# Constant filler matmuls added to the tensor-engine step of the attention and routing pipeline

A Trainium2 kernel in raw Bass, reviewed for correctness before it was run.

## The reference

~~~python
import numpy as np
import jax
import jax.numpy as jnp
def _softmax(x, axis=-1):
    return jax.nn.softmax(x, axis=axis)
def _gelu(x):
    return jax.nn.gelu(x, approximate=True)
def _silu(x):
    return jax.nn.silu(x)
def _sigmoid(x):
    return jax.nn.sigmoid(x)
def _layernorm(x, axis=-1, eps=1e-05):
    m = jnp.mean(x, axis=axis, keepdims=True)
    v = jnp.var(x, axis=axis, keepdims=True)
    return (x - m) / jnp.sqrt(v + eps)
def _scatter_add(tgt, idx, src, axis=0):
    return tgt.at[idx].add(src)
def _segment_sum(src, seg, n):
    return jax.ops.segment_sum(src, seg, n)
kernel_name = 'mk_rec_standalone_d1_rec_r8_3a41ec'
def setup_inputs(seed: int=0):
    np.random.seed(seed)
    _w = jnp.asarray
    def _rec_inputs():
        import jax
        import jax.numpy as jnp
        _rk = jax.random.key(seed)
        r_x = -0.000392918 + 0.999932 * jax.random.normal(jax.random.fold_in(_rk, 1), (512, 32, 128), jnp.float32)
        r_noise = 0.000227908 + 0.99994 * jax.random.normal(jax.random.fold_in(_rk, 2), (512, 32, 8), jnp.float32)
        return (r_x, r_noise)
    r_x, r_noise = _rec_inputs()
    def _L0_rec_setup():
        import jax, jax.numpy as jnp
        import numpy as np
        NEG_INF = -1e+30
        def _layer_norm(x, w, b, eps=1e-05):
            mu = jnp.mean(x, axis=-1, keepdims=True)
            var = jnp.mean(jnp.square(x - mu), axis=-1, keepdims=True)
            return (x - mu) * jax.lax.rsqrt(var + eps) * w + b
        key = jax.random.key(seed)
        ks = jax.random.split(key, 24)
        B, T, C = (512, 32, 128)
        H, hs = (4, 32)
        E, K = (8, 2)
        Hf = 4 * C
        s = 0.02
        inp = {'x': jax.random.normal(ks[0], (B, T, C), jnp.float32), 'noise': jax.random.normal(ks[1], (B, T, E), jnp.float32), 'ln1_w': jnp.ones((C,), jnp.float32), 'ln1_b': jnp.zeros((C,), jnp.float32), 'ln2_w': jnp.ones((C,), jnp.float32), 'ln2_b': jnp.zeros((C,), jnp.float32), 'Wq': s * jax.random.normal(ks[2], (H, C, hs), jnp.float32), 'Wk': s * jax.random.normal(ks[3], (H, C, hs), jnp.float32), 'Wv': s * jax.random.normal(ks[4], (H, C, hs), jnp.float32), 'Wo': s * jax.random.normal(ks[5], (C, C), jnp.float32), 'bo': jnp.zeros((C,), jnp.float32), 'Wr': s * jax.random.normal(ks[6], (C, E), jnp.float32), 'br': jnp.zeros((E,), jnp.float32), 'Wn': s * jax.random.normal(ks[7], (C, E), jnp.float32), 'bn': jnp.zeros((E,), jnp.float32), 'Wsk': s * jax.random.normal(ks[8], (C, 1), jnp.float32), 'bsk': jnp.zeros((1,), jnp.float32), 'W1': s * jax.random.normal(ks[9], (E, C, Hf), jnp.float32), 'b1': jnp.zeros((E, Hf), jnp.float32), 'W2': s * jax.random.normal(ks[10], (E, Hf, C), jnp.float32), 'b2': jnp.zeros((E, C), jnp.float32), 'top_k': K}
        return inp
    _L0_rec_all = _L0_rec_setup()
    _L0_rec_in = {k: v for k, v in _L0_rec_all.items() if k in ('ln1_w', 'ln1_b', 'ln2_w', 'ln2_b', 'Wq', 'Wk', 'Wv', 'Wo', 'bo', 'Wr', 'br', 'Wn', 'bn', 'Wsk', 'bsk', 'W1', 'b1', 'W2', 'b2')}
    del _L0_rec_all
    return {'r_x': r_x, 'r_noise': r_noise, 'L0_rec_ln1_w': _L0_rec_in['ln1_w'], 'L0_rec_ln1_b': _L0_rec_in['ln1_b'], 'L0_rec_ln2_w': _L0_rec_in['ln2_w'], 'L0_rec_ln2_b': _L0_rec_in['ln2_b'], 'L0_rec_Wq': _L0_rec_in['Wq'], 'L0_rec_Wk': _L0_rec_in['Wk'], 'L0_rec_Wv': _L0_rec_in['Wv'], 'L0_rec_Wo': _L0_rec_in['Wo'], 'L0_rec_bo': _L0_rec_in['bo'], 'L0_rec_Wr': _L0_rec_in['Wr'], 'L0_rec_br': _L0_rec_in['br'], 'L0_rec_Wn': _L0_rec_in['Wn'], 'L0_rec_bn': _L0_rec_in['bn'], 'L0_rec_Wsk': _L0_rec_in['Wsk'], 'L0_rec_bsk': _L0_rec_in['bsk'], 'L0_rec_W1': _L0_rec_in['W1'], 'L0_rec_b1': _L0_rec_in['b1'], 'L0_rec_W2': _L0_rec_in['W2'], 'L0_rec_b2': _L0_rec_in['b2']}
def reference(r_x, r_noise, L0_rec_ln1_w, L0_rec_ln1_b, L0_rec_ln2_w, L0_rec_ln2_b, L0_rec_Wq, L0_rec_Wk, L0_rec_Wv, L0_rec_Wo, L0_rec_bo, L0_rec_Wr, L0_rec_br, L0_rec_Wn, L0_rec_bn, L0_rec_Wsk, L0_rec_bsk, L0_rec_W1, L0_rec_b1, L0_rec_W2, L0_rec_b2):
    import jax
    import jax.numpy as jnp
    def _L0_rec_ref(x, noise, ln1_w, ln1_b, ln2_w, ln2_b, Wq, Wk, Wv, Wo, bo, Wr, br, Wn, bn, Wsk, bsk, W1, b1, W2, b2, top_k):
        import jax, jax.numpy as jnp
        import numpy as np
        NEG_INF = -1e+30
        def _layer_norm(x, w, b, eps=1e-05):
            mu = jnp.mean(x, axis=-1, keepdims=True)
            var = jnp.mean(jnp.square(x - mu), axis=-1, keepdims=True)
            return (x - mu) * jax.lax.rsqrt(var + eps) * w + b
        B, T, C = x.shape
        E = Wr.shape[-1]
        h = _layer_norm(x, ln1_w, ln1_b)
        q = jnp.einsum('btc,hcs->bhts', h, Wq)
        k = jnp.einsum('btc,hcs->bhts', h, Wk)
        v = jnp.einsum('btc,hcs->bhts', h, Wv)
        scale = float(C) ** (-0.5)
        wei = jnp.einsum('bhts,bhus->bhtu', q, k) * scale
        causal = jnp.tril(jnp.ones((T, T), bool))
        wei = jnp.where(causal, wei, NEG_INF)
        wei = jax.nn.softmax(wei, axis=-1)
        attn = jnp.einsum('bhtu,bhus->bhts', wei, v)
        attn = attn.transpose(0, 2, 1, 3).reshape(B, T, C)
        x = x + attn @ Wo + bo
        nx = _layer_norm(x, ln2_w, ln2_b)
        logits = nx @ Wr + br
        noise_logits = nx @ Wn + bn
        noisy = logits + noise * jax.nn.softplus(noise_logits)
        _, idx = jax.lax.top_k(noisy, top_k)
        topmask = jax.nn.one_hot(idx, E, dtype=bool).any(axis=-2)
        router_out = jax.nn.softmax(jnp.where(topmask, noisy, NEG_INF), axis=-1)
        skip_prob = jax.nn.sigmoid(nx @ Wsk + bsk)[..., 0]
        non_skip = skip_prob <= 0.5
        expert_out = jnp.zeros_like(nx)
        for e in range(E):
            fe = jax.nn.relu(nx @ W1[e] + b1[e]) @ W2[e] + b2[e]
            expert_out = expert_out + router_out[..., e:e + 1] * fe
        final = jnp.where(non_skip[..., None], x + expert_out, x)
        return final
    y = _L0_rec_ref(r_x, r_noise, L0_rec_ln1_w, L0_rec_ln1_b, L0_rec_ln2_w, L0_rec_ln2_b, L0_rec_Wq, L0_rec_Wk, L0_rec_Wv, L0_rec_Wo, L0_rec_bo, L0_rec_Wr, L0_rec_br, L0_rec_Wn, L0_rec_bn, L0_rec_Wsk, L0_rec_bsk, L0_rec_W1, L0_rec_b1, L0_rec_W2, L0_rec_b2, 2)
    return y
_drawn_inputs = setup_inputs
def setup_inputs(seed=0):
    import zlib
    import numpy as np
    out = dict(_drawn_inputs(seed))
    spreads = {'L0_rec_ln1_w': (1.0, 0.6),
     'L0_rec_ln1_b': (0.0, 0.8),
     'L0_rec_ln2_w': (1.0, 0.594),
     'L0_rec_ln2_b': (0.0, 0.517),
     'L0_rec_bo': (0.0, 0.1),
     'L0_rec_br': (0.0, 0.41),
     'L0_rec_bn': (0.0, 0.588),
     'L0_rec_b1': (0.0, 0.538),
     'L0_rec_b2': (0.0, 0.1)}
    factors = {'L0_rec_Wq': 8.0,
     'L0_rec_Wk': 8.0,
     'L0_rec_Wv': 2.706,
     'L0_rec_Wo': 2.752,
     'L0_rec_Wn': 3.513}
    for name, (base, spread) in spreads.items():
        noise = np.random.default_rng([zlib.crc32(name.encode()), seed]).standard_normal(out[name].shape)
        drawn = base * np.exp(spread * noise) if base else spread * noise
        out[name] = jnp.asarray(drawn.astype(out[name].dtype))
    for name, factor in factors.items():
        out[name] = (out[name] * factor).astype(out[name].dtype)
    return out
~~~

## The kernel before

This version passed the check below.

Parts that the change does not touch are left out, as marked.

~~~python
from contextlib import ExitStack
import concourse.bass as bass
from concourse import mybir
ALU = mybir.AluOpType
ACT = mybir.ActivationFunctionType
AX = mybir.AxisListType
F32 = mybir.dt.float32
F32R = mybir.dt.float32r
BF16 = mybir.dt.bfloat16
U32 = mybir.dt.uint32
P = 128
EPS = 1e-5
NEG = -1e30
def wait(eng, sem, value):
    if not (isinstance(value, int) and value <= 0):
        eng.wait_ge(sem, value)
def build(nc, x, noise, ln1_w, ln1_b, ln2_w, ln2_b, Wq, Wk, Wv, Wo, bo, Wr, br, Wn, bn, Wsk, bsk,
          W1, b1, W2, b2, out):
    B, T, C = x.shape
    H, _, HS = Wq.shape
    E, _, HF = W1.shape
    K = 2
    N = B * T
    J = 4
    G = J * P
    NG = N // G
    NB = P // T
    CH = HF // P
    MG = K * N // G + E
    ER = N + G
    RW = 132
    LW = 96
    NL = 2 * E + 1
    FAR = 1 << 24
    BLANKS = 5
    SCALE = float(C) ** -0.5
    assert C == P and HS == 32 and T == 32 and H * HS == C and NG % 4 == 0 and MG % 4 == 0
    xt = x.rearrange("b t c -> (b t) c").rearrange("(n p) c -> p n c", p=P)
    noise_t = noise.rearrange("b t e -> (b t) e").rearrange("(n p) e -> p n e", p=P)
    out_t = out.rearrange("b t c -> (b t) c").rearrange("(n p) c -> p n c", p=P)
    rows = nc.dram_tensor("expert_rows", [E * ER + BLANKS * G, RW], F32, kind="Internal").ap()
    results = nc.dram_tensor("expert_results", [K * N, C], F32, kind="Internal").ap()
    results_t = results.rearrange("(k n p) c -> p k n c", k=K, p=P)
    wsplit1 = nc.dram_tensor("split_weights1", [E * P, 2 * HF + CH], F32, kind="Internal").ap()
    wsplit2 = nc.dram_tensor("split_weights2", [E * P, 2 * HF + 1], F32, kind="Internal").ap()
    ctx = ExitStack()
    with ctx:
        def sb(name, shape, dt=F32):
            return ctx.enter_context(nc.sbuf_tensor(name, shape, dt))
        def sem(name):
            return ctx.enter_context(nc.semaphore(name))
        ident = sb("ident", [P, P])
        before = sb("before", [P, P], BF16)
        ones = sb("ones", [P, P], BF16)
        zeros = sb("zeros", [P, P])
        causal = sb("causal", [P, T])
        in_batch = sb("in_batch", [P, NB, T])
        expert_no = sb("expert_no", [P, E])
        wq = sb("wq", [C, H, HS])
        wk = sb("wk", [C, H, HS])
        wv = sb("wv", [C, H, HS])
        wo = sb("wo", [C, C])
        wrouter = sb("wrouter", [C, LW])
        brouter = sb("brouter", [P, NL])
        wq_parts = sb("wq_parts", [C, 2, C], F32R)
        wk_parts = sb("wk_parts", [C, 2, C], F32R)
        bo_rest = sb("bo_rest", [3, 3, C])
        bo_part = sb("bo_part", [3, 3, C], BF16)
        bo_own = sb("bo_own", [3, C])
        bo_rows = sb("bo_rows", [3, J, C], BF16)
        norm1 = sb("norm1", [C, 2])
        norm2 = sb("norm2", [C, 2])
        one = sb("one", [P, 1])
        xres = sb("xres", [P, N // P, C])
        noise_sb = sb("noise_sb", [P, N // P, E])
        gates = sb("gates", [P, N // P, K])
        keep = sb("keep", [P, N // P])
        gdiff = sb("gdiff", [P, N // P])
        gexp = sb("gexp", [P, N // P])
        gden = sb("gden", [P, N // P])
        gfirst = sb("gfirst", [P, N // P])
        gsecond = sb("gsecond", [P, N // P])
        fill = sb("fill", [P, E])
        stats = sb("stats", [P, 2, J, 6])
        moments = sb("moments", [P, 2, J, 2])
        var_eps = sb("var_eps", [P, 2, J])
        log_var = sb("log_var", [P, 2, J])
        rstd0 = sb("rstd0", [P, 2, J])
        newt_a = sb("newt_a", [P, 2, J])
        newt_b = sb("newt_b", [P, 2, J])
        rstd = sb("rstd", [P, 2, J])
        shift = sb("shift", [P, 2, J])
        z1 = sb("z1", [P, 2, J, C])
        z2 = sb("z2", [P, 2, J, C])
        hT = sb("hT", [C, G])
        qT = sb("qT", [C, G])
        kT = sb("kT", [C, G])
        v_sb = sb("v_sb", [P, 2, J, C])
        sc = sb("sc", [P, H, J, T])
        sc_m = sb("sc_m", [P, H, J, T])
        smax = sb("smax", [P, H, J])
        probs = sb("probs", [P, H, J, T])
        psum_row = sb("psum_row", [P, H, J])
        prec = sb("prec", [P, H, J])
        pn = sb("pn", [P, H, J, T])
        pT = sb("pT", [P, 2, H, J, T])
        oT = sb("oT", [C, J, NB, T])
        nT = sb("nT", [C, G])
        logit = sb("logit", [P, J, NL])
        nabs = sb("nabs", [P, J, E])
        nexp = sb("nexp", [P, J, E])
        nlog = sb("nlog", [P, J, E])
        spl = sb("spl", [P, J, E])
        nsp = sb("nsp", [P, J, E])
        noisy = sb("noisy", [P, J, E])
        top = sb("top", [P, J, 8])
        top_i = sb("top_i", [P, J, 8], U32)
        top_f = sb("top_f", [P, K, J])
        far = sb("far", [P, J])
        row_sum = sb("row_sum", [P, K * J])
        hot = sb("hot", [P, K, J, E])
        hot_any = sb("hot_any", [P, J, E], BF16)
        rowno = sb("rowno", [P, J, E])
        rowhot = sb("rowhot", [P, K * J, E])
# ... lines 125 to 170 left out
        ps = ctx.enter_context(nc.psum_tensor("ps", [P, 8, 512], F32))
# ... lines 172 to 215 left out
        s_p_norm = sem("p_norm")
        s_pT_made = sem("pT_made")
        s_o_made = sem("o_made")
        s_oT_made = sem("oT_made")
        s_wo_made = sem("wo_made")
        s_x1_made = sem("x1_made")
        s_z2T_made = sem("z2T_made")
        s_nT_made = sem("nT_made")
        s_logits_made = sem("logits_made")
        s_route = sem("route")
        s_noise_exp = sem("noise_exp")
        s_noise_log = sem("noise_log")
        s_rank_made = sem("rank_made")
        s_pay_word = sem("pay_word")
        s_token_next = sem("token_next")
        s_pay_made = sem("pay_made")
        s_word_made = sem("word_made")
        s_sent0 = sem("sent0")
        s_sent1 = sem("sent1")
        s_table = sem("table")
        s_gate_exp = sem("gate_exp")
        s_gate = sem("gate")
        s_pads_out = sem("pads_out")
        s_zeros_set = sem("zeros_set")
        s_results_zeroed = sem("results_zeroed")
        s_e_in0 = sem("e_in0")
        s_e_in1 = sem("e_in1")
        s_e_in2 = sem("e_in2")
        s_e_in3 = sem("e_in3")
        s_w1_in0 = sem("w1_in0")
        s_w1_in1 = sem("w1_in1")
        s_w1_in2 = sem("w1_in2")
        s_w1_in3 = sem("w1_in3")
        s_w2_in0 = sem("w2_in0")
        s_w2_in1 = sem("w2_in1")
        s_w2_in2 = sem("w2_in2")
        s_w2_in3 = sem("w2_in3")
        s_words_kept = sem("words_kept")
        s_xgT_made = sem("xgT_made")
        s_x32_made = sem("x32_made")
        s_x_hi = sem("x_hi")
        s_x_lo = sem("x_lo")
        s_h_made = sem("h_made")
        s_h32_made = sem("h32_made")
        s_h_hi = sem("h_hi")
        s_h_lo = sem("h_lo")
        s_y_part = sem("y_part")
        s_yT_made = sem("yT_made")
        s_yrow_made = sem("yrow_made")
        s_yrow_copied = sem("yrow_copied")
        s_res_out0 = sem("res_out0")
        s_res_out1 = sem("res_out1")
        s_res_out2 = sem("res_out2")
        s_res_out3 = sem("res_out3")
        s_f_in0 = sem("f_in0")
        s_f_in1 = sem("f_in1")
        s_f_in2 = sem("f_in2")
        s_f_in3 = sem("f_in3")
        s_f_half = sem("f_half")
        s_f_made = sem("f_made")
        s_f_out0 = sem("f_out0")
        s_f_out1 = sem("f_out1")
        x_in, sent = [s_x_in0, s_x_in1], [s_sent0, s_sent1]
        w1_in, w2_in = [s_w1_in0, s_w1_in1, s_w1_in2, s_w1_in3], [s_w2_in0, s_w2_in1, s_w2_in2, s_w2_in3]
        e_in = [s_e_in0, s_e_in1, s_e_in2, s_e_in3]
        res_out = [s_res_out0, s_res_out1, s_res_out2, s_res_out3]
        f_in, f_out = [s_f_in0, s_f_in1, s_f_in2, s_f_in3], [s_f_out0, s_f_out1]
        Y_BANKS = (4, 7)
        NORM = 7
        ROUTE = 18
        SENT = 16 * K * J
        CONSTS = 16 * 11
        BO_SPLIT = 9
        TABLE = 17
        pay_u = pay[:].bitcast(U32)
        blank_u = blank[:].bitcast(U32)
        def pair(n, par, per):
            if isinstance(n, int):
                return (n // 2) * per
            return n * (per // 2) - par * (per // 2)
        def quad(n, slot, per):
            if isinstance(n, int):
                return (n // 4) * per
            return n * (per // 4) - slot * (per // 4)
        def blocks(eng, body):
            eng.wait_ge(s_table, TABLE)
            used = eng.value_load(blocks_more[0:1, 0:1], min_val=0, max_val=MG - 4) + 4
            for i in range(4):
                body(i, i)
            with eng.Fori(4, MG - 3, 4) as i:
                with eng.If(i < used):
                    for d in range(4):
                        body(i + d, d)
            return used
        def tiles(a, n):
            return a[:, bass.ds(n * J, J), :]
        def tile(a, n, j):
            return a[:, bass.ds(n * J + j, 1), :]
        def pipeline(eng, step):
            for t in range(-2, 5):
                step(t, t % 2)
            with eng.Fori(5, NG - 4, 2) as t:
                step(t, 1)
                step(t + 1, 0)
            for t in range(NG - 3, NG + 3):
                step(t, t % 2)
        def apart(eng, *waits):
            known = [(q, v if isinstance(v, int) else eng.to_reg(v)) for q, v in waits]
            if not all(isinstance(v, int) for _, v in known):
                eng.wait_ge(s_pool_consts, 1)
            for q, v in known:
                wait(eng, q, v)
        def live(n):
            return not isinstance(n, int) or 0 <= n < NG
        def has(i):
            return not isinstance(i, int) or i >= 0
        def upto(n):
            return min(n, NG) if isinstance(n, int) else n
        block = ctx.enter_context(nc.Block())
        @block.sync
        def _(sp):
            def load_x(n, par):
                apart(sp, (s_z1, n - 1))
                sp.dma_start(tiles(xres, n), xt[:, bass.ds(n * J, J), :]).then_inc(x_in[par], 16)
            def zero_results(n):
                sp.dma_start(results[bass.ds(n * K * G, K * G), :].rearrange("(p r) c -> p r c", p=P),
                             zeros[:].unsqueeze(1).to_broadcast([P, K * J, C])).then_inc(s_results_zeroed, 16)
            load_x(0, 0)
            load_x(1, 1)
            sp.dma_start(norm1[:, 0:1], ln1_w.unsqueeze(1)).then_inc(s_consts_in, 16)
            sp.dma_start(norm1[:, 1:2], ln1_b.unsqueeze(1)).then_inc(s_consts_in, 16)
            sp.dma_start(norm2[:, 0:1], ln2_w.unsqueeze(1)).then_inc(s_consts_in, 16)
            sp.dma_start(norm2[:, 1:2], ln2_b.unsqueeze(1)).then_inc(s_consts_in, 16)
            sp.dma_start(wq[:], Wq.rearrange("h c s -> c h s")).then_inc(s_consts_in, 16)
            sp.dma_start(wk[:], Wk.rearrange("h c s -> c h s")).then_inc(s_consts_in, 16)
            sp.dma_start(wv[:], Wv.rearrange("h c s -> c h s")).then_inc(s_consts_in, 16)
            sp.dma_start(wo[:], Wo).then_inc(s_consts_in, 16)
# ... lines 353 to 379 left out
            sp.wait_ge(s_blank_word, 1)
            for e in range(BLANKS):
                sp.dma_start(rows[E * ER + e * G:E * ER + (e + 1) * G, :].rearrange("(p j) c -> p j c", j=J),
                             blank[:]).then_inc(s_blank_out, 16)
            sp.wait_ge(s_table, TABLE)
            for e in range(E):
                first = sp.value_load(fill_u[0:1, e:e + 1], min_val=0, max_val=E * ER - G)
                sp.dma_start(rows[bass.ds(first, G), :].rearrange("(p j) c -> p j c", j=J),
                             blank[:]).then_inc(s_pads_out, 16)
            sp.wait_ge(s_blank_out, 16 * BLANKS)
            sp.wait_ge(s_pads_out, 16 * E)
            sp.wait_ge(s_bias_out, 32)
            sp.wait_ge(s_cut_out, 32 * E)
            for q in sent:
                sp.wait_ge(q, SENT * NG // 2)
            def load_block(i, slot):
                row = sp.value_load(rows_at[0:1, bass.ds(i, 1)], min_val=0, max_val=E * ER + (BLANKS - 1) * G)
                at = sp.value_load(weights_at[0:1, bass.ds(i, 1)], min_val=0, max_val=(E - 1) * P)
                apart(sp, (s_x32_made, i - 3),
                          (s_words_kept, i - 3))
                sp.dma_start(xg[slot], rows[bass.ds(row, G), :].rearrange("(p j) c -> p j c", j=J)
                             ).then_inc(e_in[slot], 16)
                apart(sp, (s_yT_made, i - 3))
                sp.dma_start(w1x[:, slot].bitcast(F32), wsplit1[bass.ds(at, P), :]).then_inc(w1_in[slot], 16)
                sp.dma_start(w2x[:, slot].bitcast(F32), wsplit2[bass.ds(at, P), :]).then_inc(w2_in[slot], 16)
            load_block(0, 0)
            used = blocks(sp, lambda i, slot: load_block(i + 1, (slot + 1) % 4))
            apart(sp, *[(q, used * (16 * J // 4)) for q in res_out])
            def load_results(n, slot):
                apart(sp, (s_f_made, n - 3))
                for k in range(K):
                    sp.dma_start(yin[slot][:, k], results_t[:, k, bass.ds(n * J, J), :]).then_inc(f_in[slot], 16)
            for n in range(4):
                load_results(n, n)
            with sp.Fori(4, NG - 3, 4) as n:
                for d in range(4):
                    load_results(n + d, d)
        @block.tensor
        def _(pe):
            def transposes(to, of, ready):
                for j in range(J):
                    m = nc.tensor.transpose(to[:, j * P:(j + 1) * P], of[:, j], ident[:])
                m.then_inc(ready, 1)
            def step(t, par):
                odd = 1 - par
                def scores(j):
                    if not live(t):
                        return
                    for b in range(NB):
                        for h in range(H):
                            at = slice(j * P + b * T, j * P + (b + 1) * T)
                            m = nc.tensor.matmul(ps[b * T:(b + 1) * T, h, j * T:(j + 1) * T],
                                                 qT[h * HS:(h + 1) * HS, at], kT[h * HS:(h + 1) * HS, at],
                                                 start=True, stop=True,
                                                 tile_position=(h * HS, b * T))
                    if j == J - 1:
                        m.then_inc(s_s_made, 1)
                def values(j):
                    if not live(t - 1):
                        return
                    for h in range(H):
                        for b in range(NB):
                            m = nc.tensor.matmul(ps[h * HS:(h + 1) * HS, b, P + j * T:P + (j + 1) * T],
                                                 v_sb[b * T:(b + 1) * T, odd, j, h * HS:(h + 1) * HS],
                                                 pT[b * T:(b + 1) * T, odd, h, j, :], start=True, stop=True,
                                                 tile_position=(b * T, h * HS))
                    if j == J - 1:
                        m.then_inc(s_o_made, 1)
                def projection(bank, parts):
                    nc.tensor.matmul(ps[:, bank, :], parts[:, 0], hT_hi, start=True, stop=False)
                    nc.tensor.matmul(ps[:, bank, :], parts[:, 1], hT_hi, start=False, stop=False)
                    return nc.tensor.matmul(ps[:, bank, :], parts[:, 0], hT_lo, start=False, stop=True)
                if live(t):
                    apart(pe, (s_k_copied, t + 1),
                              (s_oT_made, t - 1),
                              (s_s_masked, t))
                scores(0)
                n = t - 3
                if live(n):
                    pe.wait_ge(s_nT_made, n + 1)
                    wait(pe, s_route, n * ROUTE)
                    for j in range(J):
                        m = nc.tensor.matmul(ps[:, 7, j * LW:(j + 1) * LW], nT[:, j * P:(j + 1) * P], wrouter[:],
                                             start=True, stop=True)
                    m.then_inc(s_logits_made, 1)
                n = t + 1
                if live(n):
                    pe.wait_ge(s_z1, n + 1)
                    wait(pe, s_x1_made, n - 2)
                    transposes(ps[:, 4, :], z1[:, odd], s_z1T_made)
                scores(1)
                scores(2)
                if live(n):
                    pe.wait_ge(s_hT_made, n + 1)
                    wait(pe, s_v_copied, n)
                    for j in range(J):
                        m = nc.tensor.matmul(ps[:, 5, j * P:(j + 1) * P], hT[:, j * P:(j + 1) * P],
                                             wv[:].rearrange("c h s -> c (h s)"), start=True, stop=True)
                    m.then_inc(s_v_made, 1)
                scores(3)
                if live(n):
                    pe.wait_ge(s_hT_lo, n + 1)
                    projection(4, wq_parts).then_inc(s_q_made, 1)
                    wait(pe, s_nT_made, n - 3)
                    projection(6, wk_parts).then_inc(s_k_made, 1)
                if live(t - 1):
                    apart(pe, (s_pT_made, t),
                              (s_s_masked, upto(t + 1)))
                values(0)
                values(1)
                n = t - 2
                if live(n):
                    pe.wait_ge(s_z2, n + 1)
                    wait(pe, s_k_copied, upto(n + 4))
                    transposes(ps[:, 6, :], z2[:, par], s_z2T_made)
                values(2)
                values(3)
                n = t - 3
                if live(n):
                    pe.wait_ge(s_route, n * ROUTE + 12)
                    wait(pe, s_route, n * ROUTE)
                    for j in range(J):
                        rank = ps[:, 7, 384 + j * E:384 + (j + 1) * E]
                        nc.tensor.matmul(rank, before[:], hot_any[:, j, :], start=True, stop=(j == 0))
                        for i in range(j):
                            nc.tensor.matmul(rank, ones[:], hot_any[:, i, :], start=False, stop=(i == j - 1))
                    for j in range(J):
                        m = nc.tensor.matmul(ps[:, 7, 416:416 + E], ones[:], hot_any[:, j, :],
                                             start=(j == 0), stop=(j == J - 1))
                    m.then_inc(s_rank_made, 1)
                n = t - 1
                if live(n):
                    pe.wait_ge(s_oT_made, n + 1)
                    wait(pe, s_q_copied, upto(n + 3))
                    nc.tensor.matmul(ps[:, 4, :], ones[0:3, :], bo_rows[:].rearrange("p j c -> p (j c)"),
                                     start=True, stop=False)
                    for j in range(J):
                        m = nc.tensor.matmul(ps[:, 4, j * P:(j + 1) * P], oT[:, j].rearrange("c b t -> c (b t)"),
                                             wo[:], start=False, stop=(j == J - 1))
                    m.then_inc(s_wo_made, 1)
            pe.wait_ge(s_pool_consts, 1)
            pe.wait_ge(s_consts_in, CONSTS)
            pe.wait_ge(s_qk_parts, 4)
            pe.wait_ge(s_bo_split, BO_SPLIT)
            pipeline(nc.tensor, step)
            def rows_in(i, slot):
                pe.wait_ge(e_in[slot], quad(i, slot, 16) + 16)
                wait(pe, s_x32_made, i)
                transposes(ps[:, 5, :], xg[slot][:, :, 0:C], s_xgT_made)
            def rows_out(i):
                wait(pe, s_yT_made, i + 1)
                wait(pe, s_yrow_copied, i)
                transposes(ps[:, 6, :], yT[:].rearrange("c (j p) -> c j p", j=J), s_yrow_made)
            def first_layer(i, slot, c):
                par = slot % 2
                w_hi = w1x[:, slot, c * P:(c + 1) * P]
                w_lo = w1x[:, slot, HF + c * P:HF + (c + 1) * P]
                if c == 0:
                    pe.wait_ge(s_x_lo, i + 1)
                    pe.wait_ge(w1_in[slot], quad(i, slot, 16) + 16)
                wait(pe, s_h_hi, (i - 1) * CH + c + 1)
                nc.tensor.matmul(ps[:, c, :], w_hi, xhi[:, par], start=True, stop=False)
                nc.tensor.matmul(ps[:, c, :], w_hi, xlo[:, par], start=False, stop=False)
                nc.tensor.matmul(ps[:, c, :], w_lo, xhi[:, par], start=False, stop=True).then_inc(s_h_made, 1)
            def second_layer(i, slot, c):
                w_hi = w2x[:, slot, c * P:(c + 1) * P]
                w_lo = w2x[:, slot, HF + c * P:HF + (c + 1) * P]
                if c == 0:
                    pe.wait_ge(w2_in[slot], quad(i, slot, 16) + 16)
                    wait(pe, s_yT_made, i - 1)
                pe.wait_ge(s_h_lo, i * CH + c + 1)
                bank = Y_BANKS[slot % 2]
                nc.tensor.matmul(ps[:, bank, :], w_hi, hhi[:, c], start=(c == 0), stop=False)
                nc.tensor.matmul(ps[:, bank, :], w_lo, hhi[:, c], start=False, stop=False)
                nc.tensor.matmul(ps[:, bank, :], w_hi, hlo[:, c], start=False, stop=(c == CH - 1)).then_inc(s_y_part, 1)
            def experts(i, slot):
                for c in range(CH):
                    if has(i - 1):
                        second_layer(i - 1, (slot - 1) % 4, c)
                    first_layer(i, slot, c)
                    if c == 0 and has(i - 2):
                        rows_out(i - 2)
                    if c == 1:
                        rows_in(i + 1, (slot + 1) % 4)
            pe.wait_ge(s_route, NG * ROUTE)
            pe.wait_ge(s_x1_made, NG)
            pe.wait_ge(s_nT_made, NG)
            rows_in(0, 0)
            used = blocks(nc.tensor, experts)
            for c in range(CH):
                second_layer(used - 1, 3, c)
# ... lines 571 to 884 left out
            ev.tensor_tensor(gates[:, :, 1], gsecond[:], keep[:], ALU.mult).then_inc(s_gate, 1)
            dve.wait_ge(s_gate, 5)
            def split_rows(i, par):
                dve.wait_ge(s_x32_made, i + 1)
                wait(dve, s_h_made, (i - 1) * CH)
                ev.tensor_copy(xhi[:, par], x32[:]).then_inc(s_x_hi, 1)
                dve.wait_ge(s_x_hi, i + 1)
                ev.tensor_tensor(xlo[:, par], x32[:], xhi[:, par].bitcast(F32), ALU.subtract).then_inc(s_x_lo, 1)
            def copy_yT(i, slot):
                dve.wait_ge(s_y_part, (i + 1) * CH)
                wait(dve, s_yrow_made, i)
                ev.tensor_scalar(yT[:], ps[:, Y_BANKS[slot % 2], :], w2x[:, slot, 2 * HF:2 * HF + 1].bitcast(F32), None,
                                 ALU.add).then_inc(s_yT_made, 1)
            def copy_rows(i, slot):
                dve.wait_ge(s_yrow_made, i + 1)
                wait(dve, res_out[slot], quad(i, slot, 16 * J))
                ev.tensor_copy(yrow[slot].rearrange("p j c -> p (j c)"), ps[:, 6, :]).then_inc(s_yrow_copied, 1)
            def keep_words(i, slot):
                dve.wait_ge(e_in[slot], quad(i, slot, 16) + 16)
                wait(dve, res_out[slot], quad(i, slot, 16 * J))
                ev.tensor_copy(words[:, slot], xg[slot][:, :, C].bitcast(U32)).then_inc(s_words_kept, 1)
            def experts(i, slot):
                par = slot % 2
                for c in range(CH):
                    if c == 3 and has(i - 1):
                        copy_yT(i - 1, (slot - 1) % 4)
                    dve.wait_ge(s_h_hi, i * CH + c + 1)
                    wait(dve, s_y_part, (i - 1) * CH + c + 1)
                    ev.tensor_tensor(hlo[:, c], h32[:, c % 2], hhi[:, c].bitcast(F32), ALU.subtract).then_inc(s_h_lo, 1)
                    if c == 0 and has(i - 2):
                        copy_rows(i - 2, (slot - 2) % 4)
                    if c == 1:
                        split_rows(i + 1, 1 - par)
                keep_words(i + 1, (slot + 1) % 4)
            split_rows(0, 0)
            keep_words(0, 0)
            used = blocks(nc.vector, experts)
            copy_rows(used - 2, 2)
            copy_yT(used - 1, 3)
            copy_rows(used - 1, 3)
            def combine(n, slot):
                par = slot % 2
                dve.wait_ge(f_in[slot], quad(n, slot, 16 * K) + 16 * K)
                for j in range(J):
                    m = ev.scalar_tensor_tensor(half[:, par, j:j + 1], yin[slot][:, 0, j:j + 1],
                                                tile(gates, n, j)[:, 0, 0:1], tile(xres, n, j), ALU.mult, ALU.add)
                m.then_inc(s_f_half, 1)
                dve.wait_ge(s_f_half, n + 1)
                wait(dve, f_out[par], pair(n, par, 16))
                for j in range(J):
                    m = ev.scalar_tensor_tensor(fin[:, par, j:j + 1], yin[slot][:, 1, j:j + 1],
                                                tile(gates, n, j)[:, 0, 1:2], half[:, par, j:j + 1], ALU.mult, ALU.add)
                m.then_inc(s_f_made, 1)
            for n in range(4):
                combine(n, n)
            with nc.vector.Fori(4, NG - 3, 4) as n:
                for d in range(4):
                    combine(n + d, d)
        @block.gpsimd
        def _(pool):
            g = nc.gpsimd
            g.memset(wrouter[:], 0.0).then_inc(s_router_zeroed, 1)
            g.memset(ident[:], 0.0).then_inc(s_ident_set, 1)
            g.memset(in_batch[:], 0.0).then_inc(s_mask_set, 1)
            g.memset(before[:], 1.0).then_inc(s_mask_set, 1)
            g.memset(below[:], 1.0).then_inc(s_mask_set, 1)
            g.memset(ones[:], 1.0)
            g.memset(one[:], 1.0)
            g.memset(zeros[:], 0.0).then_inc(s_zeros_set, 1)
            g.iota(expert_no[:], [[1, E]], base=1, channel_multiplier=0, allow_small_or_imprecise_dtypes=True)
            g.iota(fill[:], [[ER, E]], base=0, channel_multiplier=0, allow_small_or_imprecise_dtypes=True)
            g.iota(region_no[:], [[ER, E]], base=0, channel_multiplier=0, allow_small_or_imprecise_dtypes=True)
            g.iota(steps512[:], [[G, NG]], base=0, channel_multiplier=0, allow_small_or_imprecise_dtypes=True)
            g.iota(fours[:], [[4, MG // 4]], base=0, channel_multiplier=0, allow_small_or_imprecise_dtypes=True)
            g.iota(block_no[:], [[1, MG + 1]], base=0, channel_multiplier=0, allow_small_or_imprecise_dtypes=True)
            pool.wait_ge(s_ident_set, 1)
            g.affine_select(ident[:], ident[:], pattern=[[-1, P]], compare_op=ALU.not_equal, fill=1.0, base=0,
                            channel_multiplier=1)
            pool.wait_ge(s_mask_set, 3)
            g.affine_select(in_batch[:], in_batch[:], pattern=[[-T, NB], [-1, T]], compare_op=ALU.is_ge, fill=NEG,
                            base=0, channel_multiplier=1).then_inc(s_batch_mask, 1)
            pool.wait_ge(s_batch_mask, 1)
            g.affine_select(in_batch[:], in_batch[:], pattern=[[-T, NB], [0, T]], compare_op=ALU.is_ge, fill=0.0,
                            base=0, channel_multiplier=1)
            g.affine_select(before[:], before[:], pattern=[[1, P]], compare_op=ALU.is_gt, fill=0.0, base=0,
                            channel_multiplier=-1)
            g.affine_select(below[:], below[:], pattern=[[1, E], [-1, E]], compare_op=ALU.is_ge, fill=0.0, base=0,
                            channel_multiplier=0).then_inc(s_pool_consts, 1)
            g.iota(token[:], [[N, K], [P, J]], base=0, channel_multiplier=1,
                   allow_small_or_imprecise_dtypes=True).then_inc(s_token_next, 1)
            g.memset(pay[:], 0.0).then_inc(s_pay_zeroed, 1)
            g.memset(blank[:], 0.0).then_inc(s_blank_set, 1)
            pool.wait_ge(s_blank_set, 1)
            g.iota(blank_u[:, :, C:C + 1], [[0, J]], base=FAR, channel_multiplier=0).then_inc(s_blank_word, 1)
            def load_raw(e):
                pool.dma_start(wraw[:, 0:HF], W1[e]).then_inc(s_raw_in, 16)
                pool.dma_start(wraw[:, HF:2 * HF].rearrange("p (k c) -> p k c", c=C),
                               W2[e].rearrange("(k p) c -> p k c", p=P)).then_inc(s_raw_in, 16)
            def split_weights(e):
                pool.wait_ge(s_raw_in, 32 * (e + 1))
                wait(pool, s_cut_out, 32 * e)
                raw = wraw[:].rearrange("p (w f) -> p w f", w=2)
                g.tensor_copy(wcut[:, :, 0:HF], raw).then_inc(s_cut_high, 1)
                pool.wait_ge(s_cut_high, e + 1)
                g.tensor_tensor(wcut[:, :, HF:2 * HF], raw, wcut[:, :, 0:HF].bitcast(F32),
                                ALU.subtract).then_inc(s_cut_low, 1)
                pool.wait_ge(s_cut_low, e + 1)
                for w, split in enumerate((wsplit1, wsplit2)):
                    pool.dma_start(split[e * P:(e + 1) * P, 0:2 * HF], wcut[:, w].bitcast(F32)).then_inc(s_cut_out, 16)
                if e + 1 < E:
                    load_raw(e + 1)
            def step(t, par):
                odd = 1 - par
                n = t
                if live(n):
                    apart(pool, (s_p_inv, n + 1),
                                (s_pT_made, n))
                    g.tensor_tensor(pn[:], probs[:], prec[:].unsqueeze(3).to_broadcast([P, H, J, T]),
                                    ALU.mult).then_inc(s_p_norm, 1)
                n = t - 3
                if live(n):
                    apart(pool, (sent[odd], pair(n, odd, SENT)),
                                (s_token_next, n + 1))
                    g.tensor_copy(pay_u[:, odd, :, :, C], token[:]).then_inc(s_word_made, 1)
                    apart(pool, (s_word_made, n + 1))
                    g.tensor_scalar(token[:], token[:], float(G), None, ALU.add).then_inc(s_token_next, 1)
                    apart(pool, (s_route, n * ROUTE + 18),
                                (s_pay_made, n + 1))
                    for k in range(K):
                        for j in range(J):
                            g.indirect_dma_start(rows, bass.IndirectOffsetOnAxis(
                                ap=rows_of[:, odd, k * J + j:k * J + j + 1], axis=0),
                                pay[:, odd, k, j, :], None, bounds_check=E * ER - 1,
                                oob_is_err=False).then_inc(sent[odd], 16)
                if isinstance(t, int):
                    e = t + 2 if t < NG // 2 else t - (NG - 3) + 7
                    if e < E:
# ... lines 1022 to 1040 left out
_INS = ['r_x', 'r_noise', 'L0_rec_ln1_w', 'L0_rec_ln1_b', 'L0_rec_ln2_w', 'L0_rec_ln2_b', 'L0_rec_Wq', 'L0_rec_Wk',
        'L0_rec_Wv', 'L0_rec_Wo', 'L0_rec_bo', 'L0_rec_Wr', 'L0_rec_br', 'L0_rec_Wn', 'L0_rec_bn', 'L0_rec_Wsk',
        'L0_rec_bsk', 'L0_rec_W1', 'L0_rec_b1', 'L0_rec_W2', 'L0_rec_b2']
def kernel(**inputs):
# ... lines 1045 to 1050 left out
    for name in _INS:
        a = _np.ascontiguousarray(inputs[name])
        arrays[f"in_{name}"] = a
        args.append(nc.dram_tensor(f"in_{name}", a.shape, _mybir.dt.from_np(a.dtype), kind="ExternalInput").ap())
    out = nc.dram_tensor("out_0", inputs['r_x'].shape, _mybir.dt.float32, kind="ExternalOutput").ap()
# ... lines 1056 to 1059 left out
~~~

## The change

The attention pipeline leaves the PE array waiting between small groups of matmuls, so its clock gate can drop it back to half rate. The change issues four extra matmuls per step, placed among the `values` groups, to keep the array active. Each multiplies a constant `ones` tile by a constant `filler` tile and writes columns 256 to 511 of PSUM bank 0, which no other instruction of this phase uses. The counts `B0` to `B3` allow the amount of padding to be tuned per position.

~~~diff
--- before.py
+++ after.py
@@ -52,8 +52,9 @@
         ident = sb("ident", [P, P])
         before = sb("before", [P, P], BF16)
         ones = sb("ones", [P, P], BF16)
         zeros = sb("zeros", [P, P])
+        filler = sb("filler", [P, 2 * P], BF16)
         causal = sb("causal", [P, T])
         in_batch = sb("in_batch", [P, NB, T])
         expert_no = sb("expert_no", [P, E])
         wq = sb("wq", [C, H, HS])
@@ -280,8 +281,9 @@
         e_in = [s_e_in0, s_e_in1, s_e_in2, s_e_in3]
         res_out = [s_res_out0, s_res_out1, s_res_out2, s_res_out3]
         f_in, f_out = [s_f_in0, s_f_in1, s_f_in2, s_f_in3], [s_f_out0, s_f_out1]
         Y_BANKS = (4, 7)
+        B0, B1, B2, B3 = 1, 1, 1, 1
         NORM = 7
         ROUTE = 18
         SENT = 16 * K * J
         CONSTS = 16 * 11
@@ -444,8 +446,11 @@
                                                  pT[b * T:(b + 1) * T, odd, h, j, :], start=True, stop=True,
                                                  tile_position=(b * T, h * HS))
                     if j == J - 1:
                         m.then_inc(s_o_made, 1)
+                def busy(times):
+                    for _ in range(times):
+                        nc.tensor.matmul(ps[:, 0, 2 * P:4 * P], ones[:], filler[:], start=True, stop=True)
                 def projection(bank, parts):
                     nc.tensor.matmul(ps[:, bank, :], parts[:, 0], hT_hi, start=True, stop=False)
                     nc.tensor.matmul(ps[:, bank, :], parts[:, 1], hT_hi, start=False, stop=False)
                     return nc.tensor.matmul(ps[:, bank, :], parts[:, 0], hT_lo, start=False, stop=True)
@@ -485,16 +490,20 @@
                 if live(t - 1):
                     apart(pe, (s_pT_made, t),
                               (s_s_masked, upto(t + 1)))
                 values(0)
+                busy(B0)
                 values(1)
                 n = t - 2
                 if live(n):
                     pe.wait_ge(s_z2, n + 1)
                     wait(pe, s_k_copied, upto(n + 4))
                     transposes(ps[:, 6, :], z2[:, par], s_z2T_made)
+                busy(B1)
                 values(2)
+                busy(B2)
                 values(3)
+                busy(B3)
                 n = t - 3
                 if live(n):
                     pe.wait_ge(s_route, n * ROUTE + 12)
                     wait(pe, s_route, n * ROUTE)
@@ -949,8 +958,9 @@
             g.memset(before[:], 1.0).then_inc(s_mask_set, 1)
             g.memset(below[:], 1.0).then_inc(s_mask_set, 1)
             g.memset(ones[:], 1.0)
             g.memset(one[:], 1.0)
+            g.memset(filler[:], 1.0)
             g.memset(zeros[:], 0.0).then_inc(s_zeros_set, 1)
             g.iota(expert_no[:], [[1, E]], base=1, channel_multiplier=0, allow_small_or_imprecise_dtypes=True)
             g.iota(fill[:], [[ER, E]], base=0, channel_multiplier=0, allow_small_or_imprecise_dtypes=True)
             g.iota(region_no[:], [[ER, E]], base=0, channel_multiplier=0, allow_small_or_imprecise_dtypes=True)
~~~

## The check

The check is the build for the chip, then a run in the instruction-level simulator with its race detector on. The run must end, and the outputs must be finite and agree with the reference within bounds. The ways it can end:

A. it passes
B. a data race: two accesses to the same memory (SBUF, PSUM or DRAM) that nothing orders, a PSUM bank conflict among them
C. a semaphore race: a wait that different increments can meet, or an increment or clear that is not ordered with a wait and can change what the wait sees
D. deadlock or hang: instructions wait on each other for ever, whether the build finds the cycle, the simulator stops, or the run times out
E. NaN or inf turns up in an output or on the way
F. wrong values: finite, but they differ from the reference by more than the check allows
G. a read of memory that was never written or still holds another tile's data, or an access out of bounds
H. the build refuses the kernel: no space, an operand or instruction that the hardware rules do not allow, or a check of the builder such as low-precision accumulation
I. the chip stops the program with an error

## The review, before the run

**Operands.** `filler` is `[P, 2 * P]` BF16. GpSimd sets it right after `ones` and `one`, well before the instruction that raises `s_pool_consts`. PE runs `pe.wait_ge(s_pool_consts, 1)` before `pipeline`, so `filler` is covered exactly as `ones` already was. Shapes agree: stationary 128x128, moving 128x256, output 256 fp32 columns inside one bank.

**Values and written bits.** Scores use columns 0–127 of banks 0–3 and `values` uses 128–255, so the filler's 256–511 overlaps no live data. `start=True` clears the written bits of bank 0 but not its data. Every score and value matmul is itself `start=True, stop=True`, so no open accumulation is broken. The accumulating groups of this phase lie in banks 4, 6 and 7. Wrong values and NaN look closed.

**Semaphores.** No increment or wait is added, so all counts stand. A filler never blocks, so no new deadlock appears.

**Space.** 512 bytes per partition are added. Some allocations are hidden, so a small risk of overflow remains.

**Bank 0 ordering.** This is the real question. The Trainium skill's page "PSUM — Partial Sum Buffer" says a PE write and a ScalarE or VectorE read of the same bank and 32-partition quadrant collide even on disjoint columns. The filler writes all four quadrants of bank 0. The older code obeys this rule: `values` waits for `(s_s_masked, upto(t + 1))` although it shares no columns with the scores. `scores` likewise waits for `(s_oT_made, t - 1)`.

- `busy(B0)`, `busy(B1)` and `busy(B2)` with `live(t - 1)`: the `s_s_masked` wait shows that the scores of step t have been read. The previous step's closing `pe.wait_ge(s_oT_made, n + 1)` shows that the older output has been read. `s_o_made` is not yet raised, so nobody reads bank 0. These are safe.
- `busy(B3)`: `values(3)` ends with `m.then_inc(s_o_made, 1)`, which releases the copy from PSUM into `oT`. That copy reads bank 0, columns 128–255. PE then issues the filler into bank 0 at once. Its next wait for the reader is `pe.wait_ge(s_oT_made, n + 1)`, further down before `wo`. Nothing orders the filler against the copy.
- Could the hidden reader wait for something that PE raises after B3? At t = 1 and t = 2, `live(t - 3)` is false, so `s_rank_made` is not raised in that step. The next PE signal is `s_wo_made`, which itself needs `oT`. The pair is therefore unordered at t = 1 and t = 2 whatever the hidden code does, and probably in all 32 steps with live values (t = 1 to 32).
- t = 0: `live(0)` holds, so scores go into banks 0–3 and `s_s_made` is raised. `live(-1)` is false, so the block holding the `s_s_masked` wait is skipped, but `busy` sits outside any `live` test. All four fillers write bank 0 with no wait for the masking read of step 0. PE's first wait for that read is `(s_s_masked, t)` at t = 1.
- t = -2 and -1: no reader of bank 0 exists yet. t = NG+1 and NG+2: step NG ended on `s_oT_made >= NG`, so bank 0 is free. The expert phase then writes bank 0 from PE in program order.

**Least trusted place.** `busy(B3)` after `values(3)`, with the unguarded `busy` calls at t = 0 second. The filler should precede the matmul that raises `s_o_made`, or use a bank with no reader at that point, and the t = 0 calls need the `s_s_masked` wait. A pass would need a detector that compares only addresses. The older bank-only waits argue against that.

Chances: A 0.19, B 0.72, C 0.01, D 0.01, E 0.01, F 0.01, G 0.01, H 0.03, I 0.01.

Forecast: B

## The result

The version failed with a data race.

~~~text
PsumBankConflict: PSUM bank conflict (core 0): DVE READ(ps) and the earlier PE WRITE(ps) both use PSUM bank 0, partitions 0-31, and nothing orders them: the earlier instruction is PE instruction #104 and engine DVE is only synchronized with PE instructions through #94. Two engines may not access one 2048-byte PSUM bank within the same 32-partition quadrant at the same time, reads included and whether or not their bytes overlap (here partitions 0-127 on PE and 0-127 on DVE): the bank is one single-ported RAM per partition and the hardware does not arbitrate. On trn2 the NEFF runs to completion and NRT reports TRAINIUM_NC_ERROR_TYPE_PSUM_COLLISION (NRT_EXEC_COMPLETED_WITH_ERR, code 1004), a colliding read can return corrupted data and a colliding Activation or DVE write is mostly dropped; measured for every pairing of a PE write, an Activation read or write and a DVE read or write in one block, clean across quadrants and across banks. Order the two with a semaphore wait, or put them on different banks. (neuron-cc's scheduler fences such pairs, in a pass concourse does not run; Tile serializes the accesses to each PSUM bank.)
Prior Instruction I-865 :  PE Matmult out=[dt.float32@ps_set+256:[[4096, 128], [1, 256]]] in=[dt.bfloat16@filler_set:[[256, 128], [1, 256]], dt.bfloat16@ones_set:[[128, 128], [1, 128]]] start_tensor_calc=True stop_tensor_calc=True tile_size=(128, 128) tile_position=(0, 0) 
Current Instruction I-4225 : DVE TensorTensor wait:S[s_made]>=1 out=[dt.float32@sc_set:[[512, 128], [1, 512]]] in=[dt.float32@ps_set:[[4096, 128], [512, 4], [1, 128]], dt.float32@causal_set:[[32, 128], [0, 4], [0, 4], [1, 32]]] op=AluOpType.add  update:S[s_masked]++1
~~~

## The repair

A later version passed the same check. Against the failing version:

~~~diff
--- before.py
+++ after.py
@@ -276,19 +276,19 @@
         s_f_made = sem("f_made")
         s_f_out0 = sem("f_out0")
         s_f_out1 = sem("f_out1")
         x_in, sent = [s_x_in0, s_x_in1], [s_sent0, s_sent1]
         w1_in, w2_in = [s_w1_in0, s_w1_in1, s_w1_in2, s_w1_in3], [s_w2_in0, s_w2_in1, s_w2_in2, s_w2_in3]
         e_in = [s_e_in0, s_e_in1, s_e_in2, s_e_in3]
         res_out = [s_res_out0, s_res_out1, s_res_out2, s_res_out3]
         f_in, f_out = [s_f_in0, s_f_in1, s_f_in2, s_f_in3], [s_f_out0, s_f_out1]
         Y_BANKS = (4, 7)
-        B0, B1, B2, B3 = 1, 1, 1, 1
+        B0, B1, B2, B3 = 0, 0, 0, 0
         NORM = 7
         ROUTE = 18
         SENT = 16 * K * J
         CONSTS = 16 * 11
         BO_SPLIT = 9
         TABLE = 17
         pay_u = pay[:].bitcast(U32)
         blank_u = blank[:].bitcast(U32)
         def pair(n, par, per):
@@ -442,19 +442,19 @@
                     for h in range(H):
                         for b in range(NB):
                             m = nc.tensor.matmul(ps[h * HS:(h + 1) * HS, b, P + j * T:P + (j + 1) * T],
                                                  v_sb[b * T:(b + 1) * T, odd, j, h * HS:(h + 1) * HS],
                                                  pT[b * T:(b + 1) * T, odd, h, j, :], start=True, stop=True,
                                                  tile_position=(b * T, h * HS))
                     if j == J - 1:
                         m.then_inc(s_o_made, 1)
                 def busy(times):
-                    for _ in range(times):
+                    for _ in range(times if live(t - 1) else 0):
                         nc.tensor.matmul(ps[:, 0, 2 * P:4 * P], ones[:], filler[:], start=True, stop=True)
                 def projection(bank, parts):
                     nc.tensor.matmul(ps[:, bank, :], parts[:, 0], hT_hi, start=True, stop=False)
                     nc.tensor.matmul(ps[:, bank, :], parts[:, 1], hT_hi, start=False, stop=False)
                     return nc.tensor.matmul(ps[:, bank, :], parts[:, 0], hT_lo, start=False, stop=True)
                 if live(t):
                     apart(pe, (s_k_copied, t + 1),
                               (s_oT_made, t - 1),
                               (s_s_masked, t))
~~~

## Which parts matter

Each of these was run through the same check:

- only the part of the repair at lines 285 to 285 (from `B0, B1, B2, B3 = 1, 1, 1, 1`) of the failing version: passed the check
- only the part of the repair at lines 451 to 451 (from `for _ in range(times):`) of the failing version: failed with a data race ("PsumBankConflict: PSUM bank conflict (core 0): Activation READ(ps) and the earlier PE WRITE(ps) both use PSUM bank 0, partitions 0-31, and nothing orders them: the earlier instruction is PE instruction #238 and engine Activation is only synchronized with PE instructions through #237. Two engines may not access one 2048-byte PSUM bank within the same 32-partition quadrant at the same time, reads included and whether or not their bytes overlap (here partitions 0-127 on PE and 0-127 on Activation): the bank is one single-ported RAM per partition and the har")

## Why

The fault is that `busy` writes PSUM bank 0, in all four 32-partition quadrants, at times when another engine is free to read that bank. The filler's columns 256–511 overlap no live data, but the conflict is per bank and quadrant, not per byte.

**The pair in the message.** The reader is a DVE TensorTensor with `wait:S[s_made]>=1`. It reads 128 columns of each of four banks, adds `causal` and raises `s_masked`. Since it waits for the first `s_s_made`, it is the masking of the scores of t = 0.

Counting PE matmuls and transposes from 1 reproduces the printed numbers:

- t = -2: only the four fillers, #1–#4.
- t = -1: 4 transposes, 4 for v, 3 for q and 3 for k, then four fillers, up to #22.
- t = 0: 64 score matmuls, 4 transposes and 4 for v bring the count to #94. That one is the last score matmul and carries `m.then_inc(s_s_made, 1)`.
- Then q and k take #95–#100. `live(t - 1)` is false, so `values` issues nothing, and the fillers are #101–#104.

DVE's wait on `s_s_made` therefore covers PE through #94. Filler #104, the `busy(B3)` call of t = 0, lies beyond it. In the other direction PE does not wait for the read. The `(s_s_masked, upto(t + 1))` wait sits inside `if live(t - 1):` and is skipped, and the next wait on `s_s_masked` that runs is `(s_s_masked, t)` at t = 1. Neither side is ordered, hence the message.

**The second place.** With only the guard `live(t - 1)` applied, the run fails with PE #238 against an Activation read synchronized through #237. The same count without the first fillers gives #92 at the end of t = 0 and #170 after k in t = 1. The four `values` groups and the fillers between them end with `values(3)` at #237, which carries `m.then_inc(s_o_made, 1)`, and `busy(B3)` is #238. So the release has already been given when the filler writes bank 0. PE waits for `s_oT_made` only later, before the output projection. That the Activation read is the copy into `oT` is inferred from the synchronization point; the instruction itself is not printed.

**The repair.** `B0, B1, B2, B3 = 0, 0, 0, 0` alone passes. It removes every filler and with them both conflicts. This is a true cure of the race, but it gives up the purpose of the change, because no padding is issued any more.

The guard in `busy` cures the t = 0 conflict but fails alone on the second. With the counts at zero it has no effect. The `filler` tile, its memset, the operands and the data values have nothing to do with the fault.

A smaller repair that keeps some padding would be the guard together with `B3 = 0`, or with the B3 filler moved ahead of `values(3)` (not run). The printed code supports it. With the guard, B0–B2 follow the `s_s_masked` wait and come before `s_o_made`, and the previous step's `s_oT_made` wait precedes them. Whether a later trip would raise another conflict is not settled by the runs.

## On a chip

It could do harm on a chip: the tool message and the Trainium skill's PSUM page say that such a pair is not arbitrated, that it raises the error even where the bytes do not overlap, that the run ends with status 1004, and that colliding reads can return wrong data. Whether the filler and the read would overlap in time here is not shown, since nothing was run on a chip.

## The review in hindsight

The review chose B, and both places it named were borne out. The deciding step was to judge the filler by bank and quadrant instead of by columns. It supported this with the older code: `values` waits for `(s_s_masked, upto(t + 1))` although it shares no columns with the scores.

It then asked, for each `busy` call, what had already been released. That gave the B3 filler after `m.then_inc(s_o_made, 1)`, which the run with only the guard confirms at t = 1, and the four fillers at t = 0, of which the message confirms the last, #104.

The ranking does not follow trip order. It put `busy(B3)` after `values(3)` first and "the unguarded `busy` calls at t = 0 second". `values(3)` is empty until t = 1, so trip order alone showed that the t = 0 pair comes earlier, and that pair is the one reported. The t = 0 pair depended more on hidden code, though: between the last score and those fillers PE runs `pe.wait_ge(s_hT_lo, n + 1)`, and only the run shows that this wait does not cover the masking read. Between `values(3)` and `busy(B3)` there is no wait at all.

## What to carry to other kernels

When dummy or padding matmuls are added, treat their PSUM bank and quadrants as shared with every access of another engine to that bank, even if the columns are unused. Check that each one comes after a wait for every such access already released, and before the matmul whose semaphore releases the next one. In a software pipeline, also trace the warm-up trips: a call outside the `live` test runs where the wait that protects it is skipped. Curing one such pair can leave another, as the run with only the guard shows.
